# Pacing of the FFN weight loads on two semaphore lanes, and a new place for the GpSimd fills of the key stack

A Trainium2 kernel in raw Bass, reviewed for correctness before it was run.

## The reference

~~~python
import numpy as np
import jax
import jax.numpy as jnp
def _softmax(x, axis=-1):
    return jax.nn.softmax(x, axis=axis)
def _gelu(x):
    return jax.nn.gelu(x, approximate=True)
def _silu(x):
    return jax.nn.silu(x)
def _sigmoid(x):
    return jax.nn.sigmoid(x)
def _layernorm(x, axis=-1, eps=1e-05):
    m = jnp.mean(x, axis=axis, keepdims=True)
    v = jnp.var(x, axis=axis, keepdims=True)
    return (x - m) / jnp.sqrt(v + eps)
def _scatter_add(tgt, idx, src, axis=0):
    return tgt.at[idx].add(src)
def _segment_sum(src, seg, n):
    return jax.ops.segment_sum(src, seg, n)
kernel_name = 'mk_perceiver_d1_seqx_r8_b17c1d'
def setup_inputs(seed: int=0):
    np.random.seed(seed)
    _w = jnp.asarray
    def _rec_inputs():
        import jax
        import jax.numpy as jnp
        _rk = jax.random.key(seed)
        x = 7.22e-05 + 1 * jax.random.normal(jax.random.fold_in(_rk, 1), (2, 128, 128), jnp.float32)
        _lenS = 128 - jax.random.randint(jax.random.fold_in(_rk, 7), (2,), 0, max(1, 128 // 4) + 1, jnp.int32)
        _lenS2 = 2048 - jax.random.randint(jax.random.fold_in(_rk, 8), (2,), 0, max(1, 2048 // 4) + 1, jnp.int32)
        _ctx_1024P = jax.random.normal(jax.random.fold_in(_rk, 11), (2, 16, 128), jnp.float32)
        _ctx_1024c = jax.random.dirichlet(jax.random.fold_in(_rk, 511), 0.3 * jnp.ones((16,), jnp.float32), (2, 2048))
        _ctx_1024t = jnp.einsum('bsk,bkd->bsd', _ctx_1024c, _ctx_1024P)
        _ctx_1024t = _ctx_1024t * jax.lax.rsqrt(jnp.mean(jnp.square(_ctx_1024t)) + 1e-12) * 0.953939
        ctx_1024 = 4.13588e-05 + 0.999923 * (_ctx_1024t + 0.3 * jax.random.normal(jax.random.fold_in(_rk, 611), (2, 2048, 128), jnp.float32))
        return (x, ctx_1024)
    x, ctx_1024 = _rec_inputs()
    def _L0_xattn_setup():
        import jax, jax.numpy as jnp
        import numpy as np
        D_MODEL = 128
        NUM_HEADS = 16
        D_K = D_MODEL // NUM_HEADS
        CLAMP = 1000000000.0
        EPS = 1e-12
        def _split_heads(x):
            b, s, _ = x.shape
            return x.reshape(b, s, NUM_HEADS, D_K).transpose(0, 2, 1, 3)
        key = jax.random.key(seed)
        ks = jax.random.split(key, 11)
        B, S, D = (4, 256, D_MODEL)
        std = 1.0 / np.sqrt(D)
        inp = {'Q': jax.random.normal(ks[0], (B, S, D), jnp.float32), 'K': jax.random.normal(ks[1], (B, S, D), jnp.float32), 'V': jax.random.normal(ks[2], (B, S, D), jnp.float32), 'Wq': jax.random.normal(ks[3], (D, D), jnp.float32) * std, 'bq': jnp.zeros((D,), jnp.float32), 'Wk': jax.random.normal(ks[4], (D, D), jnp.float32) * std, 'bk': jnp.zeros((D,), jnp.float32), 'Wv': jax.random.normal(ks[5], (D, D), jnp.float32) * std, 'bv': jnp.zeros((D,), jnp.float32), 'Wo': jax.random.normal(ks[6], (D, D), jnp.float32) * std, 'bo': jnp.zeros((D,), jnp.float32)}
        return inp
    _L0_xattn_all = _L0_xattn_setup()
    _L0_xattn_in = {k: v for k, v in _L0_xattn_all.items() if k in ('Wq', 'bq', 'Wk', 'bk', 'Wv', 'bv', 'Wo', 'bo')}
    del _L0_xattn_all
    def _L0_attn_setup():
        import jax, jax.numpy as jnp
        import numpy as np
        import math
        DIM = 128
        NUM_HEADS = 16
        HEAD_DIM = DIM // NUM_HEADS
        MAX_BIAS = 8.0
        SCALE = HEAD_DIM ** (-0.5)
        def _alibi_slopes(n):
            def pow2(n):
                start = 2.0 ** (-2.0 ** (-(math.log2(n) - 3)))
                return [start * start ** i for i in range(n)]
            if math.log2(n).is_integer():
                return pow2(n)
            c = 2 ** math.floor(math.log2(n))
            return pow2(c) + _alibi_slopes(2 * c)[0::2][:n - c]
        def _rotate_half(t):
            t1, t2 = jnp.split(t, 2, axis=-1)
            return jnp.concatenate([-t2, t1], axis=-1)
        key = jax.random.key(seed)
        k1, k2, k3, k4 = jax.random.split(key, 4)
        B, N, C = (2, 256, DIM)
        x = jax.random.normal(k1, (B, N, C), dtype=jnp.float32)
        qkv_w = jax.random.normal(k2, (3 * C, C), dtype=jnp.float32) * C ** (-0.5)
        proj_w = jax.random.normal(k3, (C, C), dtype=jnp.float32) * C ** (-0.5)
        proj_b = jax.random.normal(k4, (C,), dtype=jnp.float32) * 0.01
        slopes = jnp.asarray(np.array(_alibi_slopes(NUM_HEADS), dtype=np.float32))
        return {'x': x, 'qkv_w': qkv_w, 'proj_w': proj_w, 'proj_b': proj_b, 'slopes': slopes}
    _L0_attn_all = _L0_attn_setup()
    _L0_attn_in = {k: v for k, v in _L0_attn_all.items() if k in ('qkv_w', 'proj_w', 'proj_b', 'slopes')}
    del _L0_attn_all
    def _L0_ffn_setup():
        import jax, jax.numpy as jnp
        import numpy as np
        B, L, D = (4, 64, 128)
        E, TOP_K = (16, 4)
        F = 4 * D
        key = jax.random.key(seed)
        ks = jax.random.split(key, 6)
        scale = 0.02
        return {'x': jax.random.normal(ks[0], (B, L, D), jnp.float32), 'keys': jax.random.normal(ks[1], (E, D), jnp.float32), 'w1': jax.random.normal(ks[2], (E, F, D), jnp.float32) * scale, 'b1': jnp.zeros((E, F), jnp.float32), 'w2': jax.random.normal(ks[3], (E, D, F), jnp.float32) * scale, 'b2': jnp.zeros((E, D), jnp.float32), 'rw': jax.random.normal(ks[4], (E, D), jnp.float32) * scale, 'rb': jnp.zeros((E,), jnp.float32)}
    _L0_ffn_all = _L0_ffn_setup()
    _L0_ffn_in = {k: v for k, v in _L0_ffn_all.items() if k in ('keys', 'w1', 'b1', 'w2', 'b2', 'rw', 'rb')}
    del _L0_ffn_all
    return {'x': x, 'ctx_1024': ctx_1024, 'L0_xattn_Wq': _L0_xattn_in['Wq'], 'L0_xattn_bq': _L0_xattn_in['bq'], 'L0_xattn_Wk': _L0_xattn_in['Wk'], 'L0_xattn_bk': _L0_xattn_in['bk'], 'L0_xattn_Wv': _L0_xattn_in['Wv'], 'L0_xattn_bv': _L0_xattn_in['bv'], 'L0_xattn_Wo': _L0_xattn_in['Wo'], 'L0_xattn_bo': _L0_xattn_in['bo'], 'L0_attn_qkv_w': _L0_attn_in['qkv_w'], 'L0_attn_proj_w': _L0_attn_in['proj_w'], 'L0_attn_proj_b': _L0_attn_in['proj_b'], 'L0_attn_slopes': _L0_attn_in['slopes'], 'L0_ffn_keys': _L0_ffn_in['keys'], 'L0_ffn_w1': _L0_ffn_in['w1'], 'L0_ffn_b1': _L0_ffn_in['b1'], 'L0_ffn_w2': _L0_ffn_in['w2'], 'L0_ffn_b2': _L0_ffn_in['b2'], 'L0_ffn_rw': _L0_ffn_in['rw'], 'L0_ffn_rb': _L0_ffn_in['rb']}
def reference(x, ctx_1024, L0_xattn_Wq, L0_xattn_bq, L0_xattn_Wk, L0_xattn_bk, L0_xattn_Wv, L0_xattn_bv, L0_xattn_Wo, L0_xattn_bo, L0_attn_qkv_w, L0_attn_proj_w, L0_attn_proj_b, L0_attn_slopes, L0_ffn_keys, L0_ffn_w1, L0_ffn_b1, L0_ffn_w2, L0_ffn_b2, L0_ffn_rw, L0_ffn_rb):
    import jax
    import jax.numpy as jnp
    def _L0_xattn_ref(Q, K, V, Wq, bq, Wk, bk, Wv, bv, Wo, bo):
        import jax, jax.numpy as jnp
        import numpy as np
        D_MODEL = 128
        NUM_HEADS = 16
        D_K = D_MODEL // NUM_HEADS
        CLAMP = 1000000000.0
        EPS = 1e-12
        def _split_heads(x):
            b, s, _ = x.shape
            return x.reshape(b, s, NUM_HEADS, D_K).transpose(0, 2, 1, 3)
        Qh = _split_heads(Q @ Wq.T + bq)
        Kh = _split_heads(K @ Wk.T + bk)
        Vh = _split_heads(V @ Wv.T + bv)
        scale = jnp.sqrt(jnp.asarray(D_K, Qh.dtype))
        scores = jnp.einsum('bhqd,bhkd->bhqk', Qh, Kh) / scale
        scores = scores - jnp.max(scores, axis=-1, keepdims=True)
        scores = jnp.clip(scores, -CLAMP, CLAMP)
        attn = jax.nn.softmax(scores, axis=-1)
        attn = jnp.clip(attn, EPS, None)
        attn = attn / jnp.sum(attn, axis=-1, keepdims=True)
        ctx = jnp.einsum('bhqk,bhkd->bhqd', attn, Vh)
        b, h, s, dk = ctx.shape
        ctx = ctx.transpose(0, 2, 1, 3).reshape(b, s, D_MODEL)
        return ctx @ Wo.T + bo
    def _L0_attn_ref(x, qkv_w, proj_w, proj_b, slopes):
        import jax, jax.numpy as jnp
        import numpy as np
        import math
        DIM = 128
        NUM_HEADS = 16
        HEAD_DIM = DIM // NUM_HEADS
        MAX_BIAS = 8.0
        SCALE = HEAD_DIM ** (-0.5)
        def _alibi_slopes(n):
            def pow2(n):
                start = 2.0 ** (-2.0 ** (-(math.log2(n) - 3)))
                return [start * start ** i for i in range(n)]
            if math.log2(n).is_integer():
                return pow2(n)
            c = 2 ** math.floor(math.log2(n))
            return pow2(c) + _alibi_slopes(2 * c)[0::2][:n - c]
        def _rotate_half(t):
            t1, t2 = jnp.split(t, 2, axis=-1)
            return jnp.concatenate([-t2, t1], axis=-1)
        B, N, C = x.shape
        H, D = (NUM_HEADS, HEAD_DIM)
        qkv = (x @ qkv_w.T).reshape(B, N, 3, H, D).transpose(2, 0, 3, 1, 4)
        q, k, v = (qkv[0], qkv[1], qkv[2])
        inv_freq = 1.0 / 10000.0 ** (jnp.arange(0, D, 2, dtype=jnp.float32) / D)
        freqs = jnp.arange(N, dtype=jnp.float32)[:, None] * inv_freq[None, :]
        sin = jnp.tile(jnp.sin(freqs), (1, 2))
        cos = jnp.tile(jnp.cos(freqs), (1, 2))
        q = q * cos + _rotate_half(q) * sin
        k = k * cos + _rotate_half(k) * sin
        attn = jnp.einsum('bhqd,bhkd->bhqk', q, k) * SCALE
        pos = jnp.arange(N, dtype=jnp.float32)
        diff = pos[None, :] - pos[:, None]
        diff = jnp.where(diff > 0, 0.0, diff)
        alibi = diff[None, :, :] * slopes[:, None, None] * MAX_BIAS
        attn = attn + alibi[None]
        w = jax.nn.softmax(attn, axis=-1)
        out = jnp.einsum('bhqk,bhkd->bhqd', w, v)
        out = out.transpose(0, 2, 1, 3).reshape(B, N, C)
        return out @ proj_w.T + proj_b
    def _L0_ffn_ref(x, keys, w1, b1, w2, b2, rw, rb):
        import jax, jax.numpy as jnp
        import numpy as np
        B, L, D = (4, 64, 128)
        E, TOP_K = (16, 4)
        F = 4 * D
        diff = x[:, :, None, :] - keys
        dist2 = jnp.sum(diff * diff, axis=-1)
        logits = -dist2 + jnp.einsum('bld,ed->ble', x, rw) + rb
        topv, topi = jax.lax.top_k(logits, TOP_K)
        w = jax.nn.softmax(topv, axis=-1)
        hidden = jax.nn.gelu(jnp.einsum('bld,efd->blef', x, w1) + b1, approximate=False)
        exp_out = jnp.einsum('blef,edf->bled', hidden, w2) + b2
        sel = jnp.take_along_axis(exp_out, topi[..., None], axis=2)
        fused = jnp.sum(w[..., None] * sel, axis=2)
        return fused
    x = x + _L0_xattn_ref(_layernorm(x, axis=-1), ctx_1024, ctx_1024, L0_xattn_Wq, L0_xattn_bq, L0_xattn_Wk, L0_xattn_bk, L0_xattn_Wv, L0_xattn_bv, L0_xattn_Wo, L0_xattn_bo)
    x = x + _L0_attn_ref(_layernorm(x, axis=-1), L0_attn_qkv_w, L0_attn_proj_w, L0_attn_proj_b, L0_attn_slopes)
    x = x + _L0_ffn_ref(_layernorm(x, axis=-1), L0_ffn_keys, L0_ffn_w1, L0_ffn_b1, L0_ffn_w2, L0_ffn_b2, L0_ffn_rw, L0_ffn_rb)
    return x
_drawn_inputs = setup_inputs
def setup_inputs(seed=0):
    import zlib
    import numpy as np
    out = dict(_drawn_inputs(seed))
    spreads = {'L0_xattn_bq': (0.0, 0.294),
     'L0_xattn_bk': (0.0, 2.0),
     'L0_xattn_bv': (0.0, 0.1),
     'L0_xattn_bo': (0.0, 0.1),
     'L0_ffn_b1': (0.0, 0.43),
     'L0_ffn_b2': (0.0, 0.1),
     'L0_ffn_rb': (0.0, 2.0)}
    factors = {'L0_attn_proj_b': 6.533, 'L0_ffn_rw': 8.0}
    for name, (base, spread) in spreads.items():
        noise = np.random.default_rng([zlib.crc32(name.encode()), seed]).standard_normal(out[name].shape)
        drawn = base * np.exp(spread * noise) if base else spread * noise
        out[name] = jnp.asarray(drawn.astype(out[name].dtype))
    for name, factor in factors.items():
        out[name] = (out[name] * factor).astype(out[name].dtype)
    return out
~~~

## The kernel before

This version passed the check below.

Parts that the change does not touch are left out, as marked.

~~~python
import numpy as np
import concourse.bass as bass
from concourse import mybir
from contextlib import ExitStack
B, S, D, H = 2, 128, 128, 16
DK = D // H
CTX = 2048
E, F, TOP = 16, 512, 4
FC = F // 128
NK = CTX // 128
PAIRS = H // 2
GH = 4
NG = H // GH
HALF = 64
M_ROWS = 3
TERM0 = 16
TERMS = [(0, 0), (0, 1), (0, 2), (1, 0), (1, 1), (2, 0)]
STACKS = [(0, 0, 2), (0, 2, PAIRS), (1, 0, PAIRS)]
K_RUNS = [(0, 3), (3, 2), (5, 1)]
SCALE = DK ** -0.5
LN_EPS = 1e-5
CLIP = 1e-12
MAX_BIAS = 8.0
MINUS_ONES2 = 0xBF80BF80 - (1 << 32)
def build(nc, x, ctxT, wq, wk, wv, wo, bqk, bv, bo, qkvw, projw, projb, slopes,
          keysT, w1, b1, w2, b2, rwT, rb, ident_in, blocks_in, rot_in, dist_in, tri_in, quart_in, sumrow_in, sel3_in, out):
    fp32, bf16, i32 = mybir.dt.float32, mybir.dt.bfloat16, mybir.dt.int32
    ALU, ACT, AX = mybir.AluOpType, mybir.ActivationFunctionType, mybir.AxisListType
    with ExitStack() as es:
        def sb(name, shape, dt=fp32):
            return es.enter_context(nc.sbuf_tensor(name, shape, dt))
        def sem(name):
            return es.enter_context(nc.semaphore(name))
# ... lines 34 to 48 left out
        bvB, boB, pbB, slB = (sb(n, [128, w]) for n, w in (("bvB", D), ("boB", D), ("pbB", D), ("slB", H)))
        w1s = sb("w1s", [128, E * F])
        b1s = sb("b1s", [128, E * FC])
        b2s = sb("b2s", [E, D])
        keys_s, rw_s = sb("keys_s", [128, E]), sb("rw_s", [128, E])
# ... lines 54 to 56 left out
        kr = sb("kr", [128, 2, 1024])
        kmx = sb("kmx", [128, B * H])
        vau = sb("vau", [128, B * NK, H, DK + 1])
        qst = sb("qst", [128, PAIRS, 2, B * S], bf16)
        qf = sb("qf", [128, B * S])
        qr = sb("qr", [128, B * S])
        qp = sb("qp", [128, len(TERMS), B * S], bf16)
        NE = 4
        ex = sb("ex", [128, NE, 512])
        mx2 = sb("mx2", [128, B, H, 4])
        mx = sb("mx", [128, B, H])
        mxr = sb("mxr", [128, GH])
        mpad = sb("mpad", [128, 2, GH // 2, 128], bf16)
        oS = sb("oS", [128, B, 512])
        zero = sb("zero", [128, 8])
        expo = sb("expo", [128, 64])
        st = sb("st", [128, B, 6])
        mv = sb("mv", [128, B, 2])
        rstd = sb("rstd", [128, B])
        xn = sb("xn", [128, B, D])
        xT = sb("xT", [128, B * S])
        rec = sb("rec", [128, B, H])
        cn = sb("cn", [128, B, D])
        cnT = sb("cnT", [128, B * S])
        qsq = sb("qsq", [128, B * S])
        blbk = sb("blbk", [128, H])
        kmaxc = sb("kmaxc", [B * H, 1])
        kbc = sb("kbc", [B * H, 128])
        count = sb("count", [128, B])
        fk = sb("fk", [128, 2, 128], bf16)
        fq = sb("fq", [128, 2, 2, 128], bf16)
        fv = sb("fv", [128, GH, DK + 1])
        fo = sb("fo", [128, 128])
        facc = sb("facc", [128, 128])
        sm = sb("sm", [128, B, H])
        sl8 = sb("sl8", [128, H])
        qT = sb("qT", [128, B, 128])
        kq = sb("kq", [128, B, GH, 128])
        rope0 = sb("rope0", [128, 3, 2 * D])
        neg = sb("neg", [128, 128])
        gk = sb("gk", [128, E])
        ksq2 = sb("ksq2", [128, E])
        lg = sb("lg", [128, B, E])
        lmx = sb("lmx", [128, B])
        x2s = sb("x2s", [128, B])
        rk = sb("rk", [128, B, E])
        wr = sb("wr", [128, B, E])
        wsum = sb("wsum", [128, B])
        wT = sb("wT", [E, B * S])
        sel3 = sb("sel3", [3 * E, E])
        sel3b = sb("sel3b", [3 * E, E], bf16)
        wr3 = sb("wr3", [128, B, 3, E], bf16)
        wrr = sb("wrr", [128, B, E])
        w3T = sb("w3T", [3 * E, B * S], bf16)
        nrm = sb("nrm", [128, B, H])
        qbk = sb("qbk", [128, B, H])
        sumq = sb("sumq", [128, B, H])
        low = sb("low", [128, B, H])
        onec = sb("onec", [128, 128])
        flag = sb("flag", [1, B], i32)
        parts_d = nc.dram_tensor("parts_d", [B, 2, 3, DK * PAIRS, CTX], bf16).ap()
        qparts_d = nc.dram_tensor("qparts_d", [2, len(TERMS), DK * PAIRS, B * S], bf16).ap()
        kflat = kst[:].rearrange("p b r k -> p (b r k)").bitcast(fp32)
        w2s = kflat[:, 0:E * FC * D].rearrange("p (n d) -> p n d", d=D)
        sc = [v.rearrange("p (h k) -> p h k", h=H) for v in (cT[:, 1, :], kflat[:, 12288:14336])]
        pT = [cT[:, b, :].rearrange("p (h k) -> p h k", h=H) for b in range(B)]
        cflat = cT[:].rearrange("p b k -> p (b k)")
        rope = [rope0[:], kflat[:, 8192:8192 + 6 * D].rearrange("p (t n) -> p t n", t=3)]
        rankw = [kflat[:, 10240 + 512 * n:10752 + 512 * n].rearrange("p (b e f) -> p b e f", b=B, e=E) for n in range(2)]
        yT = kflat[:, 12288:12544]
        fe, fC = kr[:, 0, 0:512], kr[:, 0, 512:1024]
        kp = w1s[:, 0:6144].bitcast(bf16).rearrange("p (n t k) -> p n t k", n=2 * B, t=3)
        ksq = ex[:].rearrange("p n k -> p (n k)").bitcast(bf16).rearrange("p (n k) -> p n k", n=2 * NG)
        hid = [cflat[:, 1024 * i:1024 * (i + 1)].rearrange("p (f t) -> p f t", f=FC) for i in range(4)]
        ps = es.enter_context(nc.psum_tensor("ps", [128, 8, 512], fp32))
        d_x, d_w, d_wq, d_wv, d_q, d_wt, d_w2, d_out, d_const, d_bl, d_bv = (sem("d_" + n) for n in (
            "x", "w", "wq", "wv", "q", "wt", "w2", "out", "const", "bl", "bv"))
        d_c0 = sem("d_c00")
        d_c = [sem(f"d_c{n}") for n in range(2 * B)]
        d_kb = [sem(f"d_kb{n}") for n in range(len(STACKS))]
        d_kd = [sem(f"d_kd{n}") for n in range(2 * B)]
        d_qd = sem("d_qd")
        d_fg, d_fc, d_fs = ([sem(f"d_{n}{b}") for b in range(B)] for n in ("fg", "fc", "fs"))
        f_C, f_Cc, f_sc, f_ex, f_max, f_pv, f_add, f_end, f_clr = ([sem(f"s_f_{n}{b}") for b in range(B)] for n in (
            "C", "Cc", "sc", "ex", "max", "pv", "add", "end", "clr"))
        s = {n: sem("s_" + n) for n in (
            "dve", "pool", "init", "rstd", "xn", "xT", "xTc", "q", "qf", "qparts", "kproj", "k0", "kr", "kparts",
            "ksq", "kn", "kmx", "v", "vau", "unitA", "redA", "mpad", "mT", "mrow", "scB", "exp", "pv", "blk", "kmxT",
            "ones", "v2", "zb", "va", "selb", "nrm", "lowa", "okc", "tab", "qkv", "rope", "qkT", "qkTc", "s2", "sc2",
            "ex2", "pT", "pTd", "pTa", "pv2", "lgt", "rex", "wts", "wTp", "wTc", "up", "gelu", "wb", "mul", "down",
            "yc", "yt", "oS", "oT", "bnd", "bndq", "cnt", "flag", "cn", "cnT", "cnTc", "o", "x1")}
        block = es.enter_context(nc.Block())
        def ring_jobs():
            out = []
            for u in range(8 * B * NG):
                out.append(("unit", u))
                if u % 8 == 0 and u:
                    out.append(("turn", u // 8 - 1))
            out.append(("turn", B * NG - 1))
            return out
        JOBS = ring_jobs()
        SLOT = {job: i % 2 for i, job in enumerate(JOBS)}
        BEFORE = {job: JOBS[i - 2] for i, job in enumerate(JOBS) if i >= 2}
        N_UNITS = 8 * B * NG
        TILES = B * NG * NK // 2
        def unit_of(u):
            g = u // 8
            return g // NG, 2 * (g % NG) + (u % 8) // 4, u % 4
        N_CONST = 17
        LEAD = 2
        AHEAD = 4
        TAIL = [2, 7]
        kst_v = kst[:].rearrange("p b r k -> p (b r) k")
        vau_v = vau[:].rearrange("p c h d -> p (c h) d")
        oS_v = oS[:].rearrange("p b n -> p (b n)")
        CHECK = TILES - 8 - LEAD
        def bad_rows(eng, b):
            eng.wait_ge(s["flag"], b + 1)
            return eng.value_load(flag[0:1, b:b + 1], min_val=0, max_val=128)
        def clip_moves(sp, b):
            with sp.If(bad_rows(sp, b)):
                with sp.Fori(0, NG) as n:
                    for r in range(2):
                        sp.dma_start(fq[:, r], qst[:, bass.ds(2 * n + r, 1), :, b * S:(b + 1) * S]
                                     .rearrange("p r a n -> p (r a) n")).then_inc(d_fg[b], 16)
                    sp.dma_start(fo[:], oS[:, b, bass.ds(128 * n, 128)]).then_inc(d_fg[b], 16)
                    with sp.Fori(0, NK) as c:
                        it = n * NK + c
                        sp.wait_ge(f_pv[b], it + 1)
                        sp.dma_start(fk[:], kst[:, b, bass.ds(2 * n, 2), bass.ds(128 * c, 128)]).then_inc(d_fc[b], 16)
                        sp.dma_start(fv[:], vau_v[:, bass.ds(c * H + n * GH + b * NK * H, GH), :]).then_inc(d_fc[b], 16)
                    sp.wait_ge(f_add[b], (n + 1) * NK)
                    sp.dma_start(oS[:, b, bass.ds(128 * n, 128)], facc[:]).then_inc(d_fs[b], 16)
                sp.wait_ge(d_fs[b], NG * 16)
                sp.wait_ge(f_end[b], 1)
        @block.sync
        def _(sp):
            sp.dma_start(wks[:], wk).then_inc(d_w, 16)
            sp.dma_start(cT[:, 0, 0:512], ctxT[0, :, 0:512]).then_inc(d_c0, 16)
            sp.dma_start(cT[:, 0, 512:1024], ctxT[0, :, 512:1024]).then_inc(d_c[0], 16)
            sp.dma_start(xs[:], x.rearrange("b s d -> s b d")).then_inc(d_x, 16)
            sp.dma_start(cols[:, 0:2], bqk).then_inc(d_w, 16)
            sp.dma_start(ident[:], ident_in).then_inc(d_x, 16)
            sp.dma_start(wqs[:], wq).then_inc(d_wq, 16)
            sp.dma_start(cT[:, 0, 1024:CTX], ctxT[0, :, 1024:CTX]).then_inc(d_c[1], 16)
            sp.dma_start(cT[:, 1, 0:1024], ctxT[1, :, 0:1024]).then_inc(d_c[2], 16)
            sp.dma_start(wvs[:], wv).then_inc(d_wv, 16)
            sp.dma_start(cT[:, 1, 1024:CTX], ctxT[1, :, 1024:CTX]).then_inc(d_c[3], 16)
            def parts_out(n):
                b, k0 = n // 2, 1024 * (n % 2)
                sp.wait_ge(s["kparts"], n + 1)
                for a in range(2):
                    sp.dma_start(parts_d[b, a, :, :, k0:k0 + 1024].rearrange("t r n -> r t n"), kp[HALF * a:HALF * a + HALF, n])\
                        .then_inc(d_kd[n], 16)
            def stack(i, parities=(0, 1)):
                b, p0, p1 = STACKS[i]
                sp.wait_ge(s["ones"], 2 * (b + 1))
                sp.wait_ge(d_kd[2 * b], 32)
                sp.wait_ge(d_kd[2 * b + 1], 32)
                for a in parities:
                    for t0, m in K_RUNS:
                        r0 = HALF * a + TERM0 + DK * t0
                        src = parts_d[b, a, 0:m].rearrange("t (d p) n -> (t d) p n", d=DK)
                        sp.dma_start(kst[r0:r0 + DK * m, b, p0:p1, :], src[:, p0:p1, :]).then_inc(d_kb[i], 16)
            parts_out(0)
            parts_out(1)
            sp.wait_ge(s["qparts"], 1)
            for a in range(2):
                sp.dma_start(qparts_d[a].rearrange("t r n -> r t n"), qp[HALF * a:HALF * a + HALF]).then_inc(d_qd, 16)
            stack(0, [0])
            sp.wait_ge(s["init"], 1)
            sp.wait_ge(d_qd, 32)
            for a in range(2):
                r0 = HALF * a + TERM0
                sp.dma_start(qst[r0:HALF * a + HALF, :, a, :],
                             qparts_d[a].rearrange("t (d p) n -> (t d) p n", d=DK)).then_inc(d_q, 16)
            stack(0, [1])
            stack(1)
            parts_out(2)
            parts_out(3)
            stack(2)
            for n in range(2 * B):
                sp.wait_ge(d_kd[n], 32)
            for n in range(4):
                sp.dma_start(w1s[:, n * E * F // 4:(n + 1) * E * F // 4], w1[:, n * E * F // 4:(n + 1) * E * F // 4])\
                    .then_inc(d_wt, 16)
            clip_moves(sp, 0)
            sp.wait_ge(s["scB"], NG * NK)
            for n in range(4):
                sp.dma_start(w2s[:, 16 * n:16 * n + 16, :], w2[:, 16 * n:16 * n + 16, :]).then_inc(d_w2, 16)
            clip_moves(sp, 1)
            sp.wait_ge(s["x1"], 1)
            sp.dma_start(out.rearrange("b s d -> s b d"), xs[:]).then_inc(d_out, 16)
            sp.wait_ge(d_out, 16)
        @block.gpsimd
        def _(pool):
            chain = [0]
            def link(ins):
                chain[0] += 1
                ins.then_inc(s["pool"], 1)
                pool.wait_ge(s["pool"], chain[0])
            def rstds(n, b0=0, b1=B):
                pool.wait_ge(s["rstd"], 2 * n + 1)
                pool.tensor_tensor(rstd[:, b0:b1], rstd[:, b0:b1], expo[:, b0:b1], ALU.pow).then_inc(s["rstd"], 1)
            pool.dma_start(blocks[:], blocks_in).then_inc(d_bl, 16)
            pool.dma_start(bvB[:], bv.broadcast_to([128, D])).then_inc(d_bv, 16)
            def ones(n):
                pool.memset(kst[:, n // 2, :, 1024 * (n % 2):1024 * (n % 2) + 1024].bitcast(i32), MINUS_ONES2).then_inc(s["ones"], 1)
            link(pool.memset(expo[:, 0:B], -0.5))
            link(pool.memset(expo[:, 32:64], 0.5))
            ones(0)
            rstds(0)
            for n in range(1, 2 * B):
                ones(n)
            link(pool.memset(onec[:], 1.0))
            link(pool.memset(mpad[:].bitcast(i32), 0))
            link(pool.memset(vau[:, :, :, DK:DK + 1], 1.0))
            pool.sem_inc(s["init"], 1)
            for n in range(B * NK // 4):
                if n == 0:
                    pool.wait_ge(d_bv, 16)
                pool.wait_ge(s["va"], n + 1)
                v4 = vau[:, 4 * n:4 * n + 4, :, 0:DK]
                pool.tensor_tensor(v4, v4, bvB[:].rearrange("p (h d) -> p h d", h=H).unsqueeze(1).broadcast_to([128, 4, H, DK]),
                                   ALU.add).then_inc(s["vau"], 1)
            pool.wait_ge(s["nrm"], 1)
            n32 = nrm[:].rearrange("p b h -> p (b h)")
            pool.tensor_tensor(n32, n32, expo[:, 32:64], ALU.pow).then_inc(s["nrm"], 1)
            for dst, src in ((wos[:], wo), (boB[:], bo.broadcast_to([128, D])), (qkvs[:], qkvw), (projs[:], projw),
                             (pbB[:], projb.broadcast_to([128, D])), (slB[:], slopes.broadcast_to([128, H])),
                             (rot[:], rot_in), (dist[:], dist_in), (tri[:], tri_in), (quart[:], quart_in), (sumrow[:], sumrow_in),
                             (b1s[:], b1), (b2s[:], b2), (keys_s[:], keysT), (rw_s[:], rwT), (rb_s[:], rb), (sel3[:], sel3_in)):
                pool.dma_start(dst, src).then_inc(d_const, 16)
            pool.wait_ge(d_const, 16 * N_CONST)
            link(pool.tensor_scalar(sl8[:], slB[:], MAX_BIAS, None, ALU.mult))
            link(pool.tensor_tensor(alibi[:], dist[:].unsqueeze(1).broadcast_to([128, H, 128]),
                                    sl8[:].unsqueeze(2).broadcast_to([128, H, 128]), ALU.mult))
            link(pool.memset(neg[:], -1.0))
            link(pool.tensor_scalar(gk[:], keys_s[:], 2.0, None, ALU.mult))
            link(pool.tensor_tensor(gk[:], gk[:], rw_s[:], ALU.add))
            link(pool.tensor_tensor(ksq2[:], keys_s[:], keys_s[:], ALU.mult))
            link(pool.tensor_tensor(xs[:], xs[:], boB[:].unsqueeze(1).broadcast_to([128, B, D]), ALU.add))
            pool.sem_inc(s["tab"], 1)
            rstds(1, 0, 1)
            rstds(2, 1, 2)
            rstds(3, 0, 1)
            rstds(4, 1, 2)
        @block.vector
        def _(dve):
            chain = [0]
            def link(ins):
                chain[0] += 1
                ins.then_inc(s["dve"], 1)
                dve.wait_ge(s["dve"], chain[0])
            def variances(bs):
                for b in bs:
                    last = dve.bn_stats(st[:, b, :], xs[:, b, :])
                link(last)
                for b in bs:
                    last = dve.bn_aggr(mv[:, b, :], st[:, b, :])
                link(last)
                b0, b1 = bs[0], bs[-1] + 1
                dve.tensor_scalar(rstd[:, b0:b1], mv[:, b0:b1, 1], LN_EPS, None, ALU.add).then_inc(s["rstd"], 1)
            def normed(n, bs):
                dve.wait_ge(s["rstd"], 2 * n + 2)
                for b in bs:
                    last = dve.tensor_scalar(xn[:, b, :], xs[:, b, :], mv[:, b, 0:1], rstd[:, b:b + 1],
                                             ALU.subtract, ALU.mult)
                last.then_inc(s["xn"], 1)
            def normed_turned(n, bs, src):
                dve.wait_ge(s["xT"], n + 1)
                dve.tensor_copy(xT[:, bs[0] * S:(bs[-1] + 1) * S], src).then_inc(s["xTc"], 1)
            def layer_norm(n):
                bs = range(B)
                variances(bs)
                normed(n, bs)
                normed_turned(n, bs, ps[:, 7, 0:B * S])
            dve.memset(qst[:].bitcast(i32), 0).then_inc(s["init"], 1)
            dve.wait_ge(d_x, 32)
            link(dve.tensor_copy(identb[:], ident[:]))
            layer_norm(0)
            def k_parts(n):
                k3 = [kp[:, n, t, :] for t in range(3)]
                rest = kr[:, n % 2]
                dve.wait_ge(s["k0"], 2 * (n + 1))
                if n == 0:
                    dve.wait_ge(d_w, 16 * 2)
                if n >= 2:
                    dve.wait_ge(s["kparts"], n - 1)
# ... lines 346 to 355 left out
            dve.tensor_tensor(qp[:, 5, :], qr[:], qp[:, 3, :], ALU.subtract).then_inc(s["qparts"], 1)
            dve.wait_ge(d_bl, 16)
            dve.tensor_copy(blocksb[:], blocks[:]).then_inc(s["blk"], 1)
            for n in range(2, 2 * B):
# ... lines 360 to 538 left out
            x2 = qsq[:].rearrange("p (b d) -> p b d", b=B)
            link(dve.tensor_tensor(x2, xn[:], xn[:], ALU.mult))
            link(dve.tensor_reduce(out=x2s[:], in_=x2, axis=AX.X, op=ALU.add))
            dve.wait_ge(s["lgt"], 1)
# ... lines 543 to 572 left out
            for e in range(E):
                dve.wait_ge(s["gelu"], FC * (e + 1))
                dve.wait_ge(s["wb"], e + 1)
                dve.tensor_tensor(hid[e % AHEAD], hid[e % AHEAD],
                                  ps[:, 4 + e % 2, 0:B * S].unsqueeze(1).broadcast_to([128, FC, B * S]), ALU.mult)\
                    .then_inc(s["mul"], 1)
            dve.wait_ge(s["down"], E)
# ... lines 580 to 583 left out
        def _(act):
            act.wait_ge(s["pool"], 1)
            act.activation(zero[:, 0:B], expo[:, 0:B], ACT.Exp)
            act.wait_ge(d_w, 16 * 2)
            def k_first(u):
                act.wait_ge(s["kproj"], u + 1)
# ... lines 590 to 662 left out
            for t in range(TILES):
# ... lines 664 to 671 left out
                if t == TILES // 2:
                    act.wait_ge(s["pv"], TILES // 2)
                    act.activation(oS[:, 0, :], ps[:, 7, :], ACT.Copy).then_inc(s["oS"], 1)
            act.wait_ge(d_const, 16 * N_CONST)
            act.activation(sel3b[:], sel3[:], ACT.Copy).then_inc(s["selb"], 1)
            least(1)
# ... lines 678 to 694 left out
            for e in range(E):
                if e >= AHEAD:
                    act.wait_ge(s["down"], e - AHEAD + 1)
                for n in range(FC):
                    act.wait_ge(s["up"], 2 * e + n // 2 + 1)
                    act.activation(hid[e % AHEAD][:, n, :], ps[:, (2 * e + n // 2) % 4, 256 * (n % 2):256 * (n % 2) + 256], ACT.Gelu,
                                   bias=b1s[:, FC * e + n:FC * e + n + 1]).then_inc(s["gelu"], 1)
        @block.tensor
        def _(pe):
# ... lines 704 to 736 left out
            def vals(n):
                if n >= 2:
                    pe.wait_ge(s["va"], n - 1)
                pe.wait_ge(d_wv, 16)
                for j in range(4):
                    c = 4 * n + j
                    last = pe.matmul(ps[:, 4 + n % 2, 128 * j:128 * j + 128], cTf[:, 128 * c:128 * c + 128], wvs[:],
                                     start=True, stop=True)
                last.then_inc(s["v"], 1)
            pe.wait_ge(d_w, 16 * 2)
            keys(0)
            keys(1)
            pe.wait_ge(s["xn"], 1)
            for b in range(B):
                last = pe.transpose(ps[:, 7, b * S:(b + 1) * S], xn[:, b, :], ident[:])
            last.then_inc(s["xT"], 1)
            keys(2)
            keys(3)
            pe.wait_ge(s["xTc"], 1)
            pe.wait_ge(d_wq, 16)
            pe.matmul(ps[:, 7, 0:B * S], wqs[:], xT[:], start=True, stop=True).then_inc(s["q"], 1)
            vals(0)
# ... lines 759 to 772 left out
            def unit(u):
                b, pair, f = unit_of(u)
                bank = 2 * SLOT["unit", u]
                if u == 0:
                    pe.wait_ge(d_q, 32)
                    pe.wait_ge(s["ksq"], NG * B)
                    pe.wait_ge(s["kr"], 2 * B)
                for i, (bs, p0, _) in enumerate(STACKS):
                    if (bs, p0, 0) == (b, pair, f):
                        pe.wait_ge(d_kb[i], 32 * len(K_RUNS))
                slot_free(("unit", u))
                for a in range(2):
# ... lines 785 to 862 left out
            def clip_path(b):
                with pe.If(bad_rows(pe, b)):
                    pe.wait_ge(d_const, 16 * N_CONST)
                    pe.sem_inc(f_pv[b], 1)
                    with pe.Fori(0, NG) as n:
# ... lines 868 to 890 left out
            def project_out(b):
                pe.wait_ge(s["cnTc"], b + 1)
                pe.wait_ge(d_const, 16 * N_CONST)
                pe.matmul(ps[:, 4 * b + 1, 128:256], cnT[:, b * S:(b + 1) * S], wos[:], start=True, stop=True).then_inc(s["o"], 1)
            def turn_normed(b):
                pe.wait_ge(s["xn"], b + 2)
                pe.transpose(ps[:, 4 * b + 1, 256:384], xn[:, b, :], ident[:]).then_inc(s["xT"], 1)
            def project_qkv(b):
                pe.wait_ge(s["xTc"], b + 2)
# ... lines 900 to 939 left out
                pe.matmul(ps[:, u, :], qT[r, b, :], kq[r, b].rearrange("p h k -> p (h k)"),
                          start=True, stop=True, tile_position=(32 * n, 0)).then_inc(s["s2"], 1)
            def turn_weights(u):
                pe.wait_ge(s["ex2"], u + 1)
                for j in range(GH):
                    last = pe.transpose(ps[:, u, 128 * j:128 * j + 128], sc[u // NG][:, GH * (u % NG) + j, :], ident[:])
                last.then_inc(s["pT"], 1)
            def attend(u):
                b, n = u // NG, u % NG
                if u % 2:
                    pe.wait_ge(s["pTa"], u // 2 + 1)
                else:
                    pe.wait_ge(s["pTd"], u // 2 + 1)
                for j in range(GH):
                    last = pe.matmul(ps[32 * j:32 * j + DK + 1, 4 * b, 128 * n:128 * n + 128], vau[:, b, GH * n + j, :],
                                     pT[b][:, GH * n + j, :], start=True, stop=True, tile_position=(0, 32 * j))
                if n == NG - 1:
                    last.then_inc(s["pv2"], 1)
            def turn_heads2(b):
                pe.wait_ge(s["cn"], B + b + 1)
                pe.transpose(ps[:, TAIL[b], 0:128], cn[:, b, :], ident[:]).then_inc(s["cnT"], 1)
            def project_out2(b):
                pe.wait_ge(s["cnTc"], B + b + 1)
                pe.matmul(ps[:, TAIL[b], 128:256], cnT[:, b * S:(b + 1) * S], projs[:], start=True, stop=True).then_inc(s["o"], 1)
            def turn_normed2(b):
                pe.wait_ge(s["xn"], B + b + 2)
                pe.transpose(ps[:, TAIL[b], 256:384], xn[:, b, :], ident[:]).then_inc(s["xT"], 1)
            def up_part(e, b, n0):
                for n in (n0, n0 + 1):
                    f0, c0 = F * e + 128 * n, 256 * (n % 2) + S * b
                    last = pe.matmul(ps[:, (2 * e + n // 2) % 4, c0:c0 + S], w1s[:, f0:f0 + 128], xT[:, b * S:(b + 1) * S],
                                     start=True, stop=True)
                if b == B - 1:
                    last.then_inc(s["up"], 1)
            def turn_sums2(b):
                pe.wait_ge(s["oS"], B + b + 1)
                for n in range(NG):
                    last = pe.transpose(ps[:, 4 * b + 1, 128 * n:128 * n + 128], oS[:, b, 128 * n:128 * n + 128], ident[:])
                last.then_inc(s["oT"], 1)
            scores2(0)
            sums_out(1)
            scores2(1)
            count_good(1)
            scores2(2)
            clip_path(1)
            turn_weights(0)
            turn_heads(1)
            scores2(3)
            project_out(1)
            turn_weights(1)
            attend(0)
            turn_normed(1)
            turn_weights(2)
            attend(1)
            project_qkv(1)
            turn_weights(3)
            attend(2)
            turn_qk(1)
            attend(3)
            for u in range(4, 7):
                scores2(u)
            turn_weights(4)
            scores2(7)
            turn_weights(5)
            attend(4)
            turn_sums2(0)
            turn_weights(6)
            attend(5)
            turn_heads2(0)
            turn_weights(7)
            project_out2(0)
            attend(6)
            attend(7)
            turn_normed2(0)
            turn_sums2(1)
            pe.wait_ge(d_wt, 16 * 4)
            pe.wait_ge(s["xTc"], 4)
            up_part(0, 0, 0)
            turn_heads2(1)
            up_part(0, 0, 2)
            project_out2(1)
            pe.wait_ge(s["tab"], 1)
            logits = [ps[:, 6, E * b:E * (b + 1)] for b in range(B)]
            pe.matmul(ps[:, 6, 0:B * E], neg[:], ksq2[:].unsqueeze(1).broadcast_to([128, B, E]), start=True, stop=False)
            pe.matmul(ps[:, 6, 0:B * E], onec[0:1, :], rb_s[:].unsqueeze(1).broadcast_to([1, B, E]), start=False, stop=False)
            up_part(1, 0, 0)
            up_part(1, 0, 2)
            turn_normed2(1)
            for b in range(B):
                pe.wait_ge(s["xTc"], 4 + b)
                last = pe.matmul(logits[b], xT[:, b * S:(b + 1) * S], gk[:], start=False, stop=(b == B - 1))
            last.then_inc(s["lgt"], 1)
            def up(e):
                if e >= 2:
                    pe.wait_ge(s["gelu"], FC * (e - 1))
                for n in range(FC):
                    f0 = F * e + 128 * n
                    last = pe.matmul(ps[:, (2 * e + n // 2) % 4, 256 * (n % 2):256 * (n % 2) + 256], w1s[:, f0:f0 + 128], xT[:],
                                     start=True, stop=True)
                    if n % 2:
                        last.then_inc(s["up"], 1)
            def weights(e):
                if e >= 2:
                    pe.wait_ge(s["mul"], e - 1)
                if e == 1:
                    pe.wait_ge(s["wTc"], 2)
                pe.matmul(ps[:, 4 + e % 2, 0:B * S], sel3b[:, e:e + 1].broadcast_to([3 * E, 128]), w3T[:], start=True, stop=True)\
                    .then_inc(s["wb"], 1)
            def down(e):
                pe.wait_ge(s["mul"], e + 1)
                for n in range(FC):
                    last = pe.matmul(ps[:, 6, 0:B * S], w2s[:, FC * e + n, :], hid[e % AHEAD][:, n, :],
                                     start=False, stop=(e == E - 1 and n == FC - 1))
                last.then_inc(s["down"], 1)
            for e in range(2):
                up_part(e, 1, 0)
                up_part(e, 1, 2)
            up(2)
            pe.wait_ge(s["wts"], 1)
            for b in range(B):
                last = pe.transpose(ps[0:3 * E, 5, b * S // 2:(b + 1) * S // 2].bitcast(bf16),
                                    wr3[:, b].rearrange("p t e -> p (t e)"), identb[:])
            last.then_inc(s["wTp"], 1)
            for b in range(B):
                last = pe.transpose(ps[0:E, 7, b * S:(b + 1) * S], wr[:, b, :], ident[:])
            last.then_inc(s["wTp"], 1)
            pe.wait_ge(s["selb"], 1)
            pe.wait_ge(s["wTc"], 1)
            weights(0)
            up(3)
            pe.wait_ge(s["wTc"], 2)
            pe.matmul(ps[:, 6, 0:B * S], b2s[:], wT[:], start=True, stop=False)
            pe.wait_ge(d_w2, 16 * 4)
            for e in range(E):
                if e + 1 < E:
                    weights(e + 1)
                down(e)
                if e + AHEAD < E:
                    up(e + AHEAD)
            pe.wait_ge(s["yc"], 1)
            for b in range(B):
                last = pe.transpose(ps[:, 7, D * b:D * b + D], yT[:, b * S:(b + 1) * S], ident[:])
            last.then_inc(s["yt"], 1)
ROWS = np.arange(D).reshape(PAIRS, 2, DK).transpose(1, 2, 0).reshape(D)
def shape_tables():
    ident = np.eye(128, dtype=np.float32)
    blocks = np.eye(H, dtype=np.float32)[ROWS // DK]
    inv = (np.float32(1.0) / np.float32(10000.0) ** (np.arange(0, DK, 2, dtype=np.float32) / np.float32(DK)))
    freqs = np.arange(S, dtype=np.float32)[:, None] * inv[None, :].astype(np.float32)
    sin, cos = np.sin(freqs), np.cos(freqs)
    rot = np.stack([np.concatenate([cos, cos], 1), np.concatenate([-sin, sin], 1)], 1).astype(np.float32)
    pos = np.arange(S, dtype=np.float32)
    dist = np.minimum(pos[None, :] - pos[:, None], 0).astype(np.float32)
    tri = np.broadcast_to(np.tril(np.ones((E, E), np.float32), -1)[None], (128, E, E)).copy()
    quart = np.tile(np.repeat(np.eye(GH, dtype=np.float32), DK, axis=0), (NG, 1))
    sumrow = np.zeros((128, GH), np.float32)
    sumrow[32 * np.arange(GH) + DK, np.arange(GH)] = 1
    return {"ident": ident, "blocks": blocks, "rot": rot, "dist": dist, "tri": tri, "quart": quart, "sumrow": sumrow, "sel3": np.tile(np.eye(E, dtype=np.float32), (3, 1)),}
def kernel(**inputs):
    import numpy as _np
    import concourse.bacc as _bacc
    from concourse import mybir as _mybir
    from concourse.bass_utils import run_bass_kernel_spmd as _run
    i = {k: _np.asarray(v) for k, v in inputs.items()}
    p = "L0_xattn_"
    arrays = {
        "x": i["x"],
        "ctxT": i["ctx_1024"].transpose(0, 2, 1),
        "wq": i[p + "Wq"][ROWS].T, "wk": i[p + "Wk"][ROWS].T, "wv": i[p + "Wv"].T, "wo": i[p + "Wo"].T,
        "bqk": _np.stack([i[p + "bq"][ROWS], i[p + "bk"][ROWS]], axis=1), "bv": i[p + "bv"][None], "bo": i[p + "bo"][None],
        "qkvw": i["L0_attn_qkv_w"].T, "projw": i["L0_attn_proj_w"].T, "projb": i["L0_attn_proj_b"][None],
        "slopes": i["L0_attn_slopes"][None],
        "keysT": i["L0_ffn_keys"].T,
        "w1": i["L0_ffn_w1"].transpose(2, 0, 1).reshape(D, E * F),
        "b1": i["L0_ffn_b1"].reshape(E * FC, 128).T,
        "w2": i["L0_ffn_w2"].reshape(E, D, FC, 128).transpose(3, 0, 2, 1).reshape(128, E * FC, D),
        "b2": i["L0_ffn_b2"], "rwT": i["L0_ffn_rw"].T, "rb": i["L0_ffn_rb"][None],
        **shape_tables(),
    }
    nc = _bacc.Bacc("TRN2", target_bir_lowering=False, num_devices=1)
    feed, args = {}, []
    for name, a in arrays.items():
        feed["in_" + name] = _np.ascontiguousarray(a)
        args.append(nc.dram_tensor("in_" + name, a.shape, _mybir.dt.from_np(a.dtype), kind="ExternalInput").ap())
    args.append(nc.dram_tensor("out_x", (B, S, D), _mybir.dt.float32, kind="ExternalOutput").ap())
    build(nc, *args)
    return _run(nc, [feed], core_ids=[0]).results[0]["out_x"]
~~~

## The change

The two large FFN weight loads are cut from four pieces into eight. They alternate between two semaphores, so at most two pieces are in flight at a time and other transfers are not queued behind a long burst. The w1 load also waits until the last key stack has landed. On GpSimd the large fills of `kst` move behind the first layer norm, so that the short `rstd` power and the normalisation are not held up by them.

~~~diff
--- before.py
+++ after.py
@@ -128,15 +128,16 @@
         kp = w1s[:, 0:6144].bitcast(bf16).rearrange("p (n t k) -> p n t k", n=2 * B, t=3)
         ksq = ex[:].rearrange("p n k -> p (n k)").bitcast(bf16).rearrange("p (n k) -> p n k", n=2 * NG)
         hid = [cflat[:, 1024 * i:1024 * (i + 1)].rearrange("p (f t) -> p f t", f=FC) for i in range(4)]
         ps = es.enter_context(nc.psum_tensor("ps", [128, 8, 512], fp32))
-        d_x, d_w, d_wq, d_wv, d_q, d_wt, d_w2, d_out, d_const, d_bl, d_bv = (sem("d_" + n) for n in (
-            "x", "w", "wq", "wv", "q", "wt", "w2", "out", "const", "bl", "bv"))
+        d_x, d_w, d_wq, d_wv, d_q, d_out, d_const, d_bl, d_bv = (sem("d_" + n) for n in (
+            "x", "w", "wq", "wv", "q", "out", "const", "bl", "bv"))
         d_c0 = sem("d_c00")
         d_c = [sem(f"d_c{n}") for n in range(2 * B)]
         d_kb = [sem(f"d_kb{n}") for n in range(len(STACKS))]
         d_kd = [sem(f"d_kd{n}") for n in range(2 * B)]
         d_qd = sem("d_qd")
+        d_wt, d_w2 = ([sem(f"d_{n}{lane}") for lane in range(2)] for n in ("w1p", "w2p"))
         d_fg, d_fc, d_fs = ([sem(f"d_{n}{b}") for b in range(B)] for n in ("fg", "fc", "fs"))
         f_C, f_Cc, f_sc, f_ex, f_max, f_pv, f_add, f_end, f_clr = ([sem(f"s_f_{n}{b}") for b in range(B)] for n in (
             "C", "Cc", "sc", "ex", "max", "pv", "add", "end", "clr"))
         s = {n: sem("s_" + n) for n in (
@@ -163,8 +164,9 @@
             g = u // 8
             return g // NG, 2 * (g % NG) + (u % 8) // 4, u % 4
         N_CONST = 17
         LEAD = 2
+        N_W = 8
         AHEAD = 4
         TAIL = [2, 7]
         kst_v = kst[:].rearrange("p b r k -> p (b r) k")
         vau_v = vau[:].rearrange("p c h d -> p (c h) d")
@@ -236,15 +238,21 @@
             parts_out(3)
             stack(2)
             for n in range(2 * B):
                 sp.wait_ge(d_kd[n], 32)
-            for n in range(4):
-                sp.dma_start(w1s[:, n * E * F // 4:(n + 1) * E * F // 4], w1[:, n * E * F // 4:(n + 1) * E * F // 4])\
-                    .then_inc(d_wt, 16)
+            sp.wait_ge(d_kb[2], 32 * len(K_RUNS))
+            for n in range(N_W):
+                if n >= 2:
+                    sp.wait_ge(d_wt[n % 2], 16 * (n // 2))
+                sp.dma_start(w1s[:, n * E * F // N_W:(n + 1) * E * F // N_W], w1[:, n * E * F // N_W:(n + 1) * E * F // N_W])\
+                    .then_inc(d_wt[n % 2], 16)
             clip_moves(sp, 0)
             sp.wait_ge(s["scB"], NG * NK)
-            for n in range(4):
-                sp.dma_start(w2s[:, 16 * n:16 * n + 16, :], w2[:, 16 * n:16 * n + 16, :]).then_inc(d_w2, 16)
+            for n in range(N_W):
+                if n >= 2:
+                    sp.wait_ge(d_w2[n % 2], 16 * (n // 2))
+                m = E * FC // N_W
+                sp.dma_start(w2s[:, m * n:m * n + m, :], w2[:, m * n:m * n + m, :]).then_inc(d_w2[n % 2], 16)
             clip_moves(sp, 1)
             sp.wait_ge(s["x1"], 1)
             sp.dma_start(out.rearrange("b s d -> s b d"), xs[:]).then_inc(d_out, 16)
             sp.wait_ge(d_out, 16)
@@ -263,11 +271,11 @@
             def ones(n):
                 pool.memset(kst[:, n // 2, :, 1024 * (n % 2):1024 * (n % 2) + 1024].bitcast(i32), MINUS_ONES2).then_inc(s["ones"], 1)
             link(pool.memset(expo[:, 0:B], -0.5))
             link(pool.memset(expo[:, 32:64], 0.5))
-            ones(0)
             rstds(0)
-            for n in range(1, 2 * B):
+            pool.wait_ge(s["xn"], 1)
+            for n in range(2 * B):
                 ones(n)
             link(pool.memset(onec[:], 1.0))
             link(pool.memset(mpad[:].bitcast(i32), 0))
             link(pool.memset(vau[:, :, :, DK:DK + 1], 1.0))
@@ -1011,9 +1019,10 @@
             attend(6)
             attend(7)
             turn_normed2(0)
             turn_sums2(1)
-            pe.wait_ge(d_wt, 16 * 4)
+            for lane in range(2):
+                pe.wait_ge(d_wt[lane], 16 * N_W // 2)
             pe.wait_ge(s["xTc"], 4)
             up_part(0, 0, 0)
             turn_heads2(1)
             up_part(0, 0, 2)
@@ -1068,9 +1077,10 @@
             weights(0)
             up(3)
             pe.wait_ge(s["wTc"], 2)
             pe.matmul(ps[:, 6, 0:B * S], b2s[:], wT[:], start=True, stop=False)
-            pe.wait_ge(d_w2, 16 * 4)
+            for lane in range(2):
+                pe.wait_ge(d_w2[lane], 16 * N_W // 2)
             for e in range(E):
                 if e + 1 < E:
                     weights(e + 1)
                 down(e)
~~~

## The check

The check is the build for the chip, then a run in the instruction-level simulator with its race detector on. The run must end, and the outputs must be finite and agree with the reference within bounds. The ways it can end:

A. it passes
B. a data race: two accesses to the same memory (SBUF, PSUM or DRAM) that nothing orders, a PSUM bank conflict among them
C. a semaphore race: a wait that different increments can meet, or an increment or clear that is not ordered with a wait and can change what the wait sees
D. deadlock or hang: instructions wait on each other for ever, whether the build finds the cycle, the simulator stops, or the run times out
E. NaN or inf turns up in an output or on the way
F. wrong values: finite, but they differ from the reference by more than the check allows
G. a read of memory that was never written or still holds another tile's data, or an access out of bounds
H. the build refuses the kernel: no space, an operand or instruction that the hardware rules do not allow, or a check of the builder such as low-precision accumulation
I. the chip stops the program with an error

## The review, before the run

**Lane counts (most at risk).**
- `N_W` is 8, so each lane carries four DMAs of 16, a final value of 64.
- The reuse wait is `sp.wait_ge(d_wt[n % 2], 16 * (n // 2))`: 16 for n=2 and 3, 32 for n=4 and 5, 48 for n=6 and 7.
- Before piece n starts, its lane has been given exactly n//2 DMAs, so the wait means all of them have landed.
- Only one DMA per lane is ever in flight, so no intermediate value can be made up of partial increments from two transfers. That is the hazard described on the Trainium skill's DMA page, "DMA: Bandwidth & Descriptors".
- PE waits for `16 * N_W // 2`, which is 64, on both lanes before the first `up_part` and before the first `down`. This matches the totals. `d_w2` has the same arithmetic.

**Coverage.**
- w1 pieces are 8192/8 = 1024 columns, and eight cover `E * F`.
- For w2, `m = E * FC // N_W` is 8, and eight pieces cover the 64 blocks. Source and destination slices match.

**Reuse of w1s.**
- `kp` lies in `w1s[:, 0:6144]`. The four waits for `d_kd[n]` at 32 still precede the load.
- The added `sp.wait_ge(d_kb[2], 32 * len(K_RUNS))` wants 96. `stack(2)` issues two parities times three runs, 6 × 16 = 96.
- Those DMAs are already issued on SP, so the wait ends once they finish.

**Reuse of kst as w2s.** `w2s` is `kflat[:, 0:8192]`, exactly batch 0 of `kst`. The load still follows `clip_moves(sp, 0)` and `sp.wait_ge(s["scB"], NG * NK)`. That is 64, equal to `TILES`. The new waits only add order.

**SP blocking.** SP now sits on DMA completions before each `clip_moves`. Those transfers have no engine in their completion path, so a PE, ACT or DVE waiting for SP inside a clip path is delayed but never part of a cycle.

**The moved fills (least trusted).**
- `ones(0)` used to precede `rstds(0)`. Now all four fills follow `pool.wait_ge(s["xn"], 1)`.
- That increment comes from DVE's `normed(0)`. It needs `rstd` at 2, which Pool's own `rstds(0)` supplies just before the wait.
- DVE up to there needs only `d_x` and its own chain. It does not need `ones`, the second `init` increment or `vau`, so there is no cycle.
- Both expo fills are linked before `rstds(0)`. ACT's `act.wait_ge(s["pool"], 1)` is met by the first linked memset, still ahead of the new wait.

**Who needs the fills.**
- `stack` waits for `2 * (b + 1)`: 2 for both batch-0 stacks and 4 for batch 1.
- The fill order is still n = 0..3, two per batch, so those counts still name the right halves.
- PE's `unit` waits for `d_kb`, which follows from the stack DMAs and so from the fills, including the constant rows that no DMA writes.
- The other views of `kst` (`sc[1]`, `rope[1]`, `rankw`, `yT`) belong to later phases. No visible consumer relied on `ones(0)` preceding the rstd increment.

**The init semaphore.** SP's wait for `init` at 1 must mean DVE's `qst` memset. Pool's `sem_inc` still follows `rstds(0)`, and now `xn` as well, so it cannot come first.

**Pool work after the fills.** `onec`, `mpad` and the `vau` ones column keep their links, and `init` is raised after them. The `vau` bias adds follow in Pool order.

**Resources and names.** The listed semaphores come to about 122, two more than before, against the 256 on the core, of which some are reserved. Names such as `d_w1p0` are unique. No SBUF or PSUM is added. Both visible uses of the old scalars `d_wt` and `d_w2` on PE were converted. A use in omitted code would fail the build, but such a line would have needed changing.

**Numerics.** No arithmetic, layout or dtype changes.

Chances: A 94%, B 1.5%, C 1%, D 1.5%, E 0.3%, F 0.4%, G 0.5%, H 0.7%, I 0.1%.

Forecast: A

## The result

The version passed the check. It also gave the right result on a Trainium2 chip.

## An earlier try

An earlier version of this change failed with a semaphore race:

~~~text
SemaphoreRace: SP (I-120) waits for semaphore $105 d_wt >= 16, which can be met by SP (I-117) (incremented it to 16) and also by SP (I-118) (incremented it to 32): on hardware the wait may pass after either.
~~~

From that version to this one:

~~~diff
--- before.py
+++ after.py
@@ -123,25 +123,26 @@
         cflat = cT[:].rearrange("p b k -> p (b k)")
         rope = [rope0[:], kflat[:, 8192:8192 + 6 * D].rearrange("p (t n) -> p t n", t=3)]
         rankw = [kflat[:, 10240 + 512 * n:10752 + 512 * n].rearrange("p (b e f) -> p b e f", b=B, e=E) for n in range(2)]
         yT = kflat[:, 12288:12544]
         fe, fC = kr[:, 0, 0:512], kr[:, 0, 512:1024]
         kp = w1s[:, 0:6144].bitcast(bf16).rearrange("p (n t k) -> p n t k", n=2 * B, t=3)
         ksq = ex[:].rearrange("p n k -> p (n k)").bitcast(bf16).rearrange("p (n k) -> p n k", n=2 * NG)
         hid = [cflat[:, 1024 * i:1024 * (i + 1)].rearrange("p (f t) -> p f t", f=FC) for i in range(4)]
         ps = es.enter_context(nc.psum_tensor("ps", [128, 8, 512], fp32))
-        d_x, d_w, d_wq, d_wv, d_q, d_wt, d_w2, d_out, d_const, d_bl, d_bv = (sem("d_" + n) for n in (
-            "x", "w", "wq", "wv", "q", "wt", "w2", "out", "const", "bl", "bv"))
+        d_x, d_w, d_wq, d_wv, d_q, d_out, d_const, d_bl, d_bv = (sem("d_" + n) for n in (
+            "x", "w", "wq", "wv", "q", "out", "const", "bl", "bv"))
         d_c0 = sem("d_c00")
         d_c = [sem(f"d_c{n}") for n in range(2 * B)]
         d_kb = [sem(f"d_kb{n}") for n in range(len(STACKS))]
         d_kd = [sem(f"d_kd{n}") for n in range(2 * B)]
         d_qd = sem("d_qd")
+        d_wt, d_w2 = ([sem(f"d_{n}{lane}") for lane in range(2)] for n in ("w1p", "w2p"))
         d_fg, d_fc, d_fs = ([sem(f"d_{n}{b}") for b in range(B)] for n in ("fg", "fc", "fs"))
         f_C, f_Cc, f_sc, f_ex, f_max, f_pv, f_add, f_end, f_clr = ([sem(f"s_f_{n}{b}") for b in range(B)] for n in (
             "C", "Cc", "sc", "ex", "max", "pv", "add", "end", "clr"))
         s = {n: sem("s_" + n) for n in (
             "dve", "pool", "init", "rstd", "xn", "xT", "xTc", "q", "qf", "qparts", "kproj", "k0", "kr", "kparts",
             "ksq", "kn", "kmx", "v", "vau", "unitA", "redA", "mpad", "mT", "mrow", "scB", "exp", "pv", "blk", "kmxT",
             "ones", "v2", "zb", "va", "selb", "nrm", "lowa", "okc", "tab", "qkv", "rope", "qkT", "qkTc", "s2", "sc2",
             "ex2", "pT", "pTd", "pTa", "pv2", "lgt", "rex", "wts", "wTp", "wTc", "up", "gelu", "wb", "mul", "down",
             "yc", "yt", "oS", "oT", "bnd", "bndq", "cnt", "flag", "cn", "cnT", "cnTc", "o", "x1")}
@@ -235,28 +236,28 @@
             stack(1)
             parts_out(2)
             parts_out(3)
             stack(2)
             for n in range(2 * B):
                 sp.wait_ge(d_kd[n], 32)
             sp.wait_ge(d_kb[2], 32 * len(K_RUNS))
             for n in range(N_W):
                 if n >= 2:
-                    sp.wait_ge(d_wt, 16 * (n - 1))
+                    sp.wait_ge(d_wt[n % 2], 16 * (n // 2))
                 sp.dma_start(w1s[:, n * E * F // N_W:(n + 1) * E * F // N_W], w1[:, n * E * F // N_W:(n + 1) * E * F // N_W])\
-                    .then_inc(d_wt, 16)
+                    .then_inc(d_wt[n % 2], 16)
             clip_moves(sp, 0)
             sp.wait_ge(s["scB"], NG * NK)
             for n in range(N_W):
                 if n >= 2:
-                    sp.wait_ge(d_w2, 16 * (n - 1))
+                    sp.wait_ge(d_w2[n % 2], 16 * (n // 2))
                 m = E * FC // N_W
-                sp.dma_start(w2s[:, m * n:m * n + m, :], w2[:, m * n:m * n + m, :]).then_inc(d_w2, 16)
+                sp.dma_start(w2s[:, m * n:m * n + m, :], w2[:, m * n:m * n + m, :]).then_inc(d_w2[n % 2], 16)
             clip_moves(sp, 1)
             sp.wait_ge(s["x1"], 1)
             sp.dma_start(out.rearrange("b s d -> s b d"), xs[:]).then_inc(d_out, 16)
             sp.wait_ge(d_out, 16)
         @block.gpsimd
         def _(pool):
             chain = [0]
             def link(ins):
                 chain[0] += 1
@@ -1013,19 +1014,20 @@
             turn_weights(6)
             attend(5)
             turn_heads2(0)
             turn_weights(7)
             project_out2(0)
             attend(6)
             attend(7)
             turn_normed2(0)
             turn_sums2(1)
-            pe.wait_ge(d_wt, 16 * N_W)
+            for lane in range(2):
+                pe.wait_ge(d_wt[lane], 16 * N_W // 2)
             pe.wait_ge(s["xTc"], 4)
             up_part(0, 0, 0)
             turn_heads2(1)
             up_part(0, 0, 2)
             project_out2(1)
             pe.wait_ge(s["tab"], 1)
             logits = [ps[:, 6, E * b:E * (b + 1)] for b in range(B)]
             pe.matmul(ps[:, 6, 0:B * E], neg[:], ksq2[:].unsqueeze(1).broadcast_to([128, B, E]), start=True, stop=False)
             pe.matmul(ps[:, 6, 0:B * E], onec[0:1, :], rb_s[:].unsqueeze(1).broadcast_to([1, B, E]), start=False, stop=False)
@@ -1070,19 +1072,20 @@
             for b in range(B):
                 last = pe.transpose(ps[0:E, 7, b * S:(b + 1) * S], wr[:, b, :], ident[:])
             last.then_inc(s["wTp"], 1)
             pe.wait_ge(s["selb"], 1)
             pe.wait_ge(s["wTc"], 1)
             weights(0)
             up(3)
             pe.wait_ge(s["wTc"], 2)
             pe.matmul(ps[:, 6, 0:B * S], b2s[:], wT[:], start=True, stop=False)
-            pe.wait_ge(d_w2, 16 * N_W)
+            for lane in range(2):
+                pe.wait_ge(d_w2[lane], 16 * N_W // 2)
             for e in range(E):
                 if e + 1 < E:
                     weights(e + 1)
                 down(e)
                 if e + AHEAD < E:
                     up(e + AHEAD)
             pe.wait_ge(s["yc"], 1)
             for b in range(B):
                 last = pe.transpose(ps[:, 7, D * b:D * b + D], yT[:, b * S:(b + 1) * S], ident[:])
~~~

## Which parts matter

Each of these was run through the same check:

- the change without its part at lines 132 to 133 (from `d_x, d_w, d_wq, d_wv, d_q, d_wt, d_w2, d_out, d_const, d_bl, d_bv = (s`) of the kernel before: passed the check

## Why

The earlier try decides the riskiest place, the semaphores of the paced loads. It kept one semaphore for all eight w1 pieces and waited with `sp.wait_ge(d_wt, 16 * (n - 1))`.

The loop first waits at n=2, for 16. By then pieces 0 and 1 have both been issued on `d_wt`. The detector refused this: the wait for 16 "can be met by SP (I-117) (incremented it to 16) and also by SP (I-118) (incremented it to 32)". A value of 16 did not say which piece had landed. The Trainium skill's page "DMA: Bandwidth & Descriptors" gives the hardware ground: the engines of one DMA finish separately, so increments of two DMAs in flight can add up to the threshold.

The final form waits with `sp.wait_ge(d_wt[n % 2], 16 * (n // 2))`. Before piece n, its lane has received exactly n//2 DMAs, so the threshold is always the lane's whole issued total: 16 at n=2 and 3, 32 at n=4 and 5, 48 at n=6 and 7. SP issues the lane's next DMA only after that wait, so no other increment can meet it. Two pieces can still be in flight, but on different lanes. The w2 loop has the same form.

PE waits for `16 * N_W // 2`, which is 64, on both lanes. That is again the full total of four DMAs each. Each lane counts only its own four pieces, so PE waits on both; waiting on one lane alone was not run.

The added wait on `d_kb[2]` asks for `32 * len(K_RUNS)`, 96. `stack(2)` issues two parities of three runs, six DMAs of 16, so 96 is the full total and only the end of all six meets it. The reuse of `w1s` over `kp` remains ordered by the four older waits on `d_kd[n]` at 32. The reuse of `kst` as `w2s` remains ordered by the unchanged wait on `s["scB"]`.

The moved fills hold through their order on Pool: `rstds(0)` comes first, then `pool.wait_ge(s["xn"], 1)`, then the four `ones(n)`. On DVE, `normed(0)` waits for `rstd` at 2 before it raises `xn`, and `rstds(0)` has already been issued to supply that count. With the two Pool lines swapped, Pool would wait for `xn` before supplying the power, while DVE would wait for `rstd` before raising `xn`, and neither could go on (not run). Fills 0 and 1 still belong to batch 0 and fills 2 and 3 to batch 1, so `sp.wait_ge(s["ones"], 2 * (b + 1))` keeps its meaning.

Taking the two names out of the scalar tuple at lines 132 to 133 was not needed. Without that part the later list assignment rebinds `d_wt` and `d_w2`, two unused semaphores remain, and the check passed.

Not settled: the Pool move and the `d_kb[2]` wait were not run separately. The earlier try differs only in semaphores, so it says nothing against them. No timing is shown.

## On a chip

A run on a Trainium2 chip also gave the right result, so what stays open is other timings of the DMA completions, which one run need not meet. For the lanes, the code closes this: each of SP's waits asks for the full total issued on its lane so far, each of PE's asks for the lane's final total, and the Trainium skill's DMA page says that only the full count means that all data has landed.

## The review in hindsight

The forecast of A was right. The deciding step was "Before piece n starts, its lane has been given exactly n//2 DMAs, so the wait means all of them have landed", followed by the remark that only one DMA per lane is ever in flight. This is exactly the property that the earlier try lacked, and the detector's message confirms that it was the one to check.

The Pool cycle was closed by finding the supplier of `rstd` at 2 ahead of the new wait, which the code supports.

One real flaw is in the ranking: the lanes are called "most at risk" and the moved fills "least trusted". The runs shown found a fault only in the semaphores of the paced loads.

## What to carry to other kernels

When DMAs are paced by waiting on their own semaphore, compare each threshold with the total issued on that semaphore when the wait runs. If the total is larger because DMAs were issued on that semaphore with no wait between them and are in flight together, several increments can meet the wait; one cure is to give each slot in flight its own semaphore so that the threshold equals the total. After splitting a semaphore into lanes, make every final consumer wait for the full count on all lanes.
